# A change to a kernel

A Trainium2 kernel in raw Bass. Each change is traced through the code before it is run; then its result is given, and at the end why.

## The inputs

From the reference program:

~~~python
kernel_name = 'mk_conv_preact_d4_conv_nchw128_r4_27c86f'
~~~

The reference program's inputs, by name, type and shape:

~~~text
x: float32 [2, 32, 64, 64]
L0_conv_mean_table: float32 [16, 16, 32]
L0_conv_std_table: float32 [16, 16, 32]
L0_conv_weight: float32 [1, 32, 1, 1]
L0_conv_bias: float32 [1, 32, 1, 1]
L1_conv_gn_weight: float32 [32]
L1_conv_gn_bias: float32 [32]
L1_conv_w1: float32 [64, 32]
L1_conv_b1: float32 [64]
L1_conv_w2: float32 [32, 64]
L1_conv_b2: float32 [32]
L2_conv_ln_w: float32 [32]
L2_conv_ln_b: float32 [32]
L2_conv_W_in: float32 [128, 32]
L2_conv_conv_w: float32 [64, 4]
L2_conv_conv_b: float32 [64]
L2_conv_W_xproj: float32 [34, 64]
L2_conv_W_dt: float32 [64, 2]
L2_conv_b_dt: float32 [64]
L2_conv_A_log: float32 [64, 16]
L2_conv_D: float32 [64]
L2_conv_W_out: float32 [32, 64]
L3_conv_weight: float32 [32, 288]
L3_conv_offset_w: float32 [18, 32, 3, 3]
L3_conv_mask_w: float32 [9, 32, 3, 3]
~~~

## The kernel

This version passes the check below. Parts that the changes do not touch are left out, as marked.

~~~python
import concourse.bass as bass
import numpy as np
from concourse import mybir
from contextlib import ExitStack
F32 = mybir.dt.float32
BF16 = mybir.dt.bfloat16
U32 = mybir.dt.uint32
ALU = mybir.AluOpType
ACT = mybir.ActivationFunctionType
AX = mybir.AxisListType
P = 128
B, C, H, W = 2, 32, 64, 64
L = H * W
HALF = L // 2
BANK = 512
WP = W + 2
DI = 64
DS = 16
PAIRS = DS // 2
CHUNK = 1024
NCHUNK = L // CHUNK
# ... lines 22 to 28 stand in the diff
GN_EPS = 1e-5
ROUND = 12582912.0
(M_IDENT, M_OWN, M_PRE, M_PAIR, M_CENTER, M_MEAN, M_LAP, M_DOWN, M_UPR, M_UP, M_UP0, M_PICKB) = range(12)
NMAT = 12
# ... lines 33 to 38 left out
W_ONE = 0
# ... lines 40 to 51 left out
class Chain:
    def __init__(self, sem):
        self.sem, self.n, self.loop = sem, 0, 0
    def __call__(self, engine, ins):
        ins.then_inc(self.sem, 1)
        self.n += 1
        engine.wait_ge(self.sem, self.loop + self.n)
# ... lines 59 to 63 left out
def build(nc, x, mats, vecs, wts, bic, anchors, base, sel, out):
    ctx = ExitStack()
    with ctx:
        def sb(name, shape, dt=F32):
            return ctx.enter_context(nc.sbuf_tensor(name, shape, dt))
        def sem(name):
            return ctx.enter_context(nc.semaphore(name))
# ... lines 71 to 74 left out
        PS = ctx.enter_context(nc.psum_tensor("PS", [P, 8, BANK], F32))
        def M(k, rows=slice(0, P), cols=slice(0, P)):
# ... lines 77 to 79 left out
        ident = M(M_IDENT)
        x_half = x.rearrange("b c (h y) w -> b h c (y w)", h=2)
        vchain = Chain(sem("dve_own"))
        def banks(first, n, rows=slice(0, P)):
            return PS[rows, first:first + n, :].rearrange("p b n -> p (b n)")
        def tell(engine, ins, signal, n=1):
            ins.then_inc(signal, 1)
            engine.wait_ge(signal, n)
# ... lines 88 to 96 left out
        def gn_bank_stats(v, q, rows=slice(0, P)):
            vchain(v, nc.vector.bn_stats(st6[rows, q, :], X[rows, q * BANK:(q + 1) * BANK]))
        def gn_partition_stats(v, rows=slice(0, P), banks_done=False):
# ... lines 100 to 106 left out
        def variance(v, n, eps, rows=slice(0, P)):
            pairs = tot[rows, 0:2 * n].rearrange("p (n s) -> p n s", s=2)
# ... lines 109 to 111 left out
        with ExitStack() as stage:
# ... lines 113 to 124 left out
            with nc.Block() as block:
# ... lines 126 to 170 left out
                def _(v):
# ... lines 172 to 197 left out
                    for n in range(4):
                        cols = slice(n * BANK, (n + 1) * BANK)
# ... lines 200 to 204 left out
        with ExitStack() as stage:
            def tile(name, shape, dt=F32):
                return stage.enter_context(nc.sbuf_tensor(name, shape, dt))
            G = tile("G", [P, HALF])
# ... lines 209 to 229 left out
            CMP_FIRST = [0] + [sum(TAPS - e for e in range(1, d)) for d in range(1, TAPS)]
# ... lines 231 to 241 left out
            BELOW = ((1, WP, -1), (1, W + 1, 0), (0, W + 1, 1))
            def below_product(engine, j):
                lo, hi, dx = BELOW[j]
# ... lines 245 to 251 left out
            with nc.Block() as block:
                @block.vector
                def _(v):
# ... lines 255 to 280 left out
                    nc.vector.tensor_tensor(prod[:, 3, 0:W + 1, :], GR[:, 0:W + 1, :], GR[:, 1:W + 2, :], ALU.mult).then_inc(S["prods"], 1)
# ... lines 282 to 295 left out
                    for n, j in enumerate((1, 0, 2)):
                        lo, hi, dx = BELOW[j]
# ... lines 298 to 320 left out
                    for dx in (-1, 0, 1):
                        lo, hi = 1 + dx, W + 1 + dx
# ... lines 323 to 327 left out
                    for dx in (-1, 0, 1):
                        lo, hi = 1 + dx, W + 1 + dx
# ... lines 330 to 359 left out
                    for n in range(4):
                        cols = slice(n * BANK, (n + 1) * BANK)
# ... lines 362 to 393 left out
                def _(pe):
# ... lines 395 to 432 left out
                    for d in range(1, TAPS):
                        n = TAPS - d
                        lo, hi = CMP_FIRST[d] * W, (CMP_FIRST[d] + n) * W
# ... lines 436 to 472 left out
        XN = sb("XN", [P, B, L])
        UZ = sb("UZ", [P, 2 * L])
# ... lines 475 to 484 left out
        def load_tokens(engine, b, h, shifts):
            q = 2 * b + h
            for j in shifts:
                first = h * HALF + 3 - j
# ... lines 489 to 495 left out
        with ExitStack() as stage:
# ... lines 497 to 501 left out
            with nc.Block() as block:
# ... lines 503 to 525 left out
                def _(act):
# ... lines 527 to 540 left out
                    for n in range(4):
                        cols = slice(n * BANK, (n + 1) * BANK)
# ... lines 543 to 547 left out
                def _(v):
# ... lines 549 to 567 left out
                    for n in range(4):
                        cols = slice(n * BANK, (n + 1) * BANK)
                        v.wait_ge(S["rstd_done"], n + 1)
                        nc.vector.tensor_tensor(sq[:, cols], PS[:, n, :], sq[:, cols], ALU.mult).then_inc(S["normed"], 1)
        scratch = sb("scratch", [P, 9 * CHUNK])
# ... lines 573 to 584 left out
        pr = {n: sem("proj_" + n) for n in ("xc_psum", "z_psum", "u_done", "z_done", "dt_psum", "v_ready", "bc_psum",
                                            "hi_done", "r_read", "clamp_done", "exp_done", "log_done", "mid_done", "parts_ready", "delta_ready")}
        sc = {n: sem("scan_" + n) for n in ("b_psum", "c_psum", "b_used", "exp_done", "h_done", "hc_done", "y_done", "y_used",
                                            "dbu_done", "du_done",
                                            "o_psum")}
        l3 = {n: sem("l3_" + n) for n in (
# ... lines 591 to 593 left out
        gathered = [sem(f"gathered{k}") for k in range(SLOTS)]
# ... lines 595 to 597 left out
        resids = [G3_0[:, 0:QUARTER], UZ[:, 0:QUARTER]]
        tabs = [t.rearrange("p (x k c) -> p x k c", k=4, c=C)
# ... lines 600 to 602 left out
        idx_all = sb("idx_all", [P, (B * GROUPS + SLOTS) * TAPS], U32)
        idx_slot = sb("idx_slot", [P, SLOTS, TAPS], U32)
        coef = sb("coef", [P, B * GROUPS, TAPS, 4])
        got = sb("got", [P, SLOTS, TAPS, 4, C])
        got_flat = got[:, :, :, :, :].rearrange("p s t k c -> p (s t k c)")
        log_tmps = [got_flat[:, 0:L], chunk_buffer(4, 4)]
        Bs = [chunk_buffer(1), chunk_buffer(2)]
        dBu = [chunk_buffer(8), got_flat[:, L:L + CHUNK]]
        dus = [chunk_buffer(0), chunk_buffer(4)]
# ... lines 612 to 647 stand in the diff
            nc.vector.tensor_copy(idx_slot[:, slot, :], idx_all[:, bass.ds((G + SLOTS) * TAPS, TAPS)])
            if not isinstance(G, int) or G:
                v.wait_ge(l3["col_done"], G)
            tell(v, nc.vector.tensor_tensor(prodg[:, 0:n, :, :].rearrange("p t k c -> p (t k) c"),
                                            got[:, slot, 0:n, :, :].rearrange("p t k c -> p (t k) c"),
# ... lines 653 to 659 left out
            v.wait_ge(l3["o_psum"], G + 1)
            nc.vector.transpose(colgs[slot][:, 0:n * C], colsum[:, 0:n * C]).then_inc(l3["col_done"], 1)
# ... lines 662 to 665 left out
        def group_multiply(pe, b, G, g, slot):
            n = NEAR if b else TAPS
            pe.wait_ge(l3["col_done"], G + 1)
            pe.wait_ge(l3["o_read"], G + (1 if slot else 2))
            nc.tensor.matmul(group_psum(slot), ident, group_pixels(b, g), start=True, stop=False)
            for t in range(n):
                last = nc.tensor.matmul(group_psum(slot), w3[:, t, :], colgs[slot][:, t * C:t * C + C], start=False, stop=(t == n - 1))
            last.then_inc(l3["o_psum"], 1)
        def group_out(act, b, G, g, slot):
# ... lines 675 to 680 stand in the diff
                if (G - 1) % GROUPS == 0:
                    pe.wait_ge(l3["resid_in"], 64 * (b + 1))
                    pe.wait_ge(l3["w3_in"], 16 * 20)
                group_multiply(pe, b, G - 1, G - 1 - b * GROUPS, (G - 1) % SLOTS)
        def tensor_turn_in_loop(pe, b, G, g, k):
            group_multiply(pe, b, G - 1, g - 1, (k - 1) % SLOTS)
        def scalar_turn(act, G):
            if G >= 1:
                b = (G - 1) // GROUPS
                group_out(act, b, G - 1, G - 1 - b * GROUPS, (G - 1) % SLOTS)
# ... lines 691 to 697 stand in the diff
        def project_delta(v, b, c):
            cols = bass.ds(c * CHUNK, CHUNK)
            v.wait_ge(pr["v_ready"], c + (4 * b + 1))
            v.wait_ge(pr["log_done"], c + (4 * b + 1))
            nc.vector.tensor_tensor(dl[:, cols], dl[:, cols], log_tmps[b][:, cols], ALU.add).then_inc(pr["delta_ready"], 1)
        def project_tensor(pe, b, between=nothing):
# ... lines 704 to 707 left out
            def tokens(n):
                cols = slice(n * BANK, (n + 1) * BANK)
# ... lines 710 to 715 left out
                nc.tensor.matmul(PS[:, n % 2, :], wx[:, :], XN[:, b, cols], start=True, stop=True).then_inc(pr["xc_psum"], 1)
# ... lines 717 to 747 left out
        def project_scalar(act, b, between=nothing):
            def gated(n):
                k = 8 * b + n
                cols = slice(n * BANK, (n + 1) * BANK)
                act.wait_ge(pr["xc_psum"], k + 1)
                nc.scalar.activation(u[:, cols], PS[:, n % 2, :], ACT.Silu, bias=V(V_CB)).then_inc(pr["u_done"], 1)
# ... lines 754 to 762 left out
            def exp(c):
                act.wait_ge(pr["clamp_done"], 4 * b + c + 1)
                cols = slice(c * CHUNK, (c + 1) * CHUNK)
                nc.scalar.activation(log_tmps[b][:, cols], log_tmps[b][:, cols], ACT.Exp).then_inc(pr["exp_done"], 1)
            def log(c):
                act.wait_ge(pr["exp_done"], 4 * b + c + 1)
                cols = slice(c * CHUNK, (c + 1) * CHUNK)
# ... lines 770 to 781 left out
        def project_vector(v, b, between=nothing):
            def preactivation(c):
                cols = slice(c * CHUNK, (c + 1) * CHUNK)
# ... lines 785 to 829 left out
        def add_states(pe, c, j):
            pe.wait_ge(sc["hc_done"], c * PAIRS + (j + 2))
# ... lines 832 to 857 left out
        def gate(v, tok, c):
            v.wait_ge(sc["y_done"], c * PAIRS + (PAIRS + 2))
            nc.vector.tensor_tensor(zy[:, tok], banks(4, 2), zy[:, tok], ALU.mult).then_inc(sc["y_used"], 1)
        def scan_vector(v, i, c, between=nothing):
            tok = bass.ds(i * CHUNK, CHUNK)
            vchain(v, nc.vector.tensor_tensor(du, dl[:, tok], u[:, tok], ALU.mult))
            for j in range(PAIRS):
                s = c * PAIRS + j
                v.wait_ge(sc["b_psum"], s + 1)
                tell(v, nc.vector.tensor_tensor(banks(0, 2), du, banks(0, 2), ALU.mult), sc["b_used"], s + 2)
                v.wait_ge(sc["exp_done"], s + 1)
                v.wait_ge(sc["hc_done"], s + 1)
# ... lines 870 to 872 left out
                v.wait_ge(sc["c_psum"], s + 1)
                v.wait_ge(sc["y_done"], s + 1)
                nc.vector.tensor_tensor(dBC[:, j % 2, :], hs, banks(2, 2), ALU.mult).then_inc(sc["hc_done"], 1)
# ... lines 876 to 888 stand in the diff
                add_states(pe, c, j)
                if c == NCHUNK - 1 and j in (5, 6):
                    output_first(pe, j - 5)
        def copy_b(act, s):
            act.wait_ge(sc["dbu_done"], s + 1)
            act.wait_ge(sc["b_psum"], s + 1)
            nc.scalar.activation(Bs[s % 2], banks(0, 2), ACT.Copy).then_inc(sc["b_used"], 1)
        def helped_scalar(act, c):
            act.wait_ge(pr["delta_ready"], c + 1)
            for j in range(PAIRS):
                s = c * PAIRS + j
# ... lines 900 to 906 stand in the diff
            for j in range(PAIRS):
                s = c * PAIRS + j
                pool.wait_ge(sc["b_used"], s + 2)
                pool.wait_ge(sc["h_done"], s + 1)
                nc.gpsimd.tensor_tensor(dBu[j % 2], dus[c % 2], Bs[j % 2], ALU.mult).then_inc(sc["dbu_done"], 1)
                if c + 1 < NCHUNK:
                    cols = slice((c + 1) * CHUNK, (c + 2) * CHUNK)
                    if j == 2:
                        pool.wait_ge(pr["v_ready"], c + 2)
                        pool.wait_ge(pr["log_done"], c + 2)
                        nc.gpsimd.tensor_tensor(dl[:, cols], dl[:, cols], log_tmps[0][:, cols], ALU.add).then_inc(pr["delta_ready"], 1)
                    if j == 4:
                        pool.wait_ge(pr["delta_ready"], c + 2)
                        nc.gpsimd.tensor_tensor(dus[(c + 1) % 2], dl[:, cols], u[:, cols], ALU.mult).then_inc(sc["du_done"], 1)
        def helped_du(v, c):
            v.wait_ge(pr["delta_ready"], c + 1)
            if c >= 2:
                v.wait_ge(sc["dbu_done"], (c - 1) * PAIRS + 2)
            nc.vector.tensor_tensor(dus[c % 2], dl[:, c * CHUNK:(c + 1) * CHUNK], u[:, c * CHUNK:(c + 1) * CHUNK],
                                    ALU.mult).then_inc(sc["du_done"], 1)
        def helped_vector(v, c):
            for j in range(PAIRS):
# ... lines 929 to 931 left out
                v.wait_ge(sc["hc_done"], s + 1)
# ... lines 933 to 939 left out
                nc.vector.tensor_tensor(dBC[:, j % 2, :], hs, banks(2, 2), ALU.mult).then_inc(sc["hc_done"], 1)
# ... lines 941 to 943 left out
        def output_half(pe, b, h, n):
            q = 2 * b + h
            last = nc.tensor.matmul(PS[32 * q:32 * q + 32, n, :], wt[:, W_OUT:W_OUT + C],
                                    zy[:, h * HALF + n * BANK:h * HALF + (n + 1) * BANK], start=True, stop=True)
# ... lines 948 to 959 stand in the diff
                if n == 2:
                    pe.wait_ge(sc["y_used"], NCHUNK * (b + 1) + 1)
                output_half(pe, b, 1, n)
        def output_vector(v, b, banks_of):
            rows = slice(64 * b, 64 * b + 64)
            for n in banks_of:
                cols = slice(n * BANK, (n + 1) * BANK)
                v.wait_ge(sc["o_psum"], 4 * b + n + 1)
                vchain(v, nc.vector.tensor_tensor(X[rows, cols], X[rows, cols], PS[rows, n, :], ALU.add))
                gn_bank_stats(v, n, rows)
        def prepare(b):
            rows = slice(64 * b, 64 * b + 64)
            n = n_idx = GROUPS * TAPS
            G3, tab = G3s[b], tabs[b]
# ... lines 974 to 981 left out
            def load_image(engine, h):
                for j in range(3):
                    first = W + h * HALF - (j - 1)
                    engine.dma_start(G3[32 * j:32 * j + 32, first:first + HALF],
                                     g4[64 * b + 32 * h:64 * b + 32 * h + 32, :]).then_inc(l3["g3_in"], 16)
            def sync(sp):
# ... lines 988 to 991 left out
                for k, (first, last) in enumerate(((0, W // 2 - 1), (W // 2 - 1, W))):
# ... lines 993 to 995 left out
                    sp.dma_start(tables[b].rearrange("(y x) n -> y x n", y=H)[:, first:last, :].rearrange("y x n -> y (x n)"),
                                 tab[rows, first:last, :, :].rearrange("p x k c -> p (x k c)")).then_inc(l3["table_in"], 16)
                sp.wait_ge(l3["off_psum"], 2 * b + 2)
                for q in range(4):
                    first = 64 * b + 32 * (q // 2)
                    sp.dma_start(resids[b][32 * q:32 * q + 32, :],
                                 X[first:first + 32, q % 2 * QUARTER:q % 2 * QUARTER + QUARTER]).then_inc(l3["resid_in"], 16)
                sp.wait_ge(l3["table_in"], 32 * (b + 1))
            def tensor(pe, between=nothing):
# ... lines 1005 to 1012 left out
                for n in range(2):
                    for q in range(4):
                        for dy in range(3):
                            first = q * QUARTER + n * BANK + dy * W
# ... lines 1017 to 1036 left out
            def vector(v, between=nothing):
# ... lines 1038 to 1054 left out
                nc.vector.tensor_copy(tab[rows, 0:W // 2 - 1, 1, :], tab[rows, 1:W // 2, 0, :]).then_inc(l3["right_ready"], 1)
                v.wait_ge(l3["corner_ready"], 4 * b + 4)
                nc.vector.tensor_copy(tab[rows, W // 2 - 1:W - 1, 1, :], tab[rows, W // 2:W, 0, :]).then_inc(l3["right_ready"], 1)
                for n in range(4):
                    lo, hi = max(16 * n, 1), 16 * n + 16
# ... lines 1060 to 1063 left out
                cols = G3.rearrange("p (y x) -> p y x", x=W)
# ... lines 1065 to 1070 left out
                def positions(half):
                    part = slice(16 * half, 16 * half + 16)
                    v.wait_ge(l3["off_psum"], 2 * b + half + 1)
                    vchain(v, nc.vector.transpose(om[:, part, :].rearrange("p g k -> p (g k)"), PS[:, 4 + half, :]))
                    vchain(v, nc.vector.tensor_tensor(yx[:, part, :], om[:, part, 0:18], bases[:, part, :], ALU.add))
                def corners(half):
# ... lines 1077 to 1083 left out
                    nc.vector.memset(prime[:, 12 + 2 * b + half:13 + 2 * b + half], 0.0).then_inc(l3["idx_ready"], 1)
# ... lines 1085 to 1107 left out
        def dense_fields(v):
            n = GROUPS * TAPS
            pair = scratch[:, HALF + 2 * n:HALF + 4 * n].rearrange("p (g k) -> p g k", k=2 * TAPS)
            y, x = (pair[:, :, 2 * NEAR + s::2] for s in range(2))
# ... lines 1112 to 1210 stand in the diff
            v.wait_ge(l3["resid_in"], 64 * B)
            if half == 0:
                v.wait_ge(l3["o_read"], GROUPS + GROUPS // 2 + 2)
# ... lines 1214 to 1222 stand in the diff
        TURN_AFTER = (0, 2, 3, 5, 7)
        TURNS = len(TURN_AFTER)
        IN_SCAN = 4
        IN_PREPARE = IN_SCAN + NCHUNK * TURNS
# ... lines 1227 to 1229 left out
        with nc.Block() as block:
            @block.sync
            def _(sp):
# ... lines 1233 to 1235 left out
                sp.wait_ge(l3["w3_zero"], 1)
                source = wts[:, W_L3:NW].rearrange("p (r c) -> p r c", c=C)
                for q in range(4):
                    own = slice(32 * q, 32 * q + 32)
                    for odd in range(2):
                        sp.dma_start(w3[own, odd:6:2, own], source[64 * odd:64 * odd + 32, 0:3, :]).then_inc(l3["w3_in"], 16)
                    for t in range(3):
                        sp.dma_start(w3[own, 6 + t, own], source[32 * t:32 * t + 32, 3, :]).then_inc(l3["w3_in"], 16)
# ... lines 1244 to 1246 left out
                for n in range(len(BATCHES)):
                    if n == 4:
                        store(sp, 0, 0, GROUPS)
                    dense_load(sp, n)
# ... lines 1251 to 1268 stand in the diff
                    first = b * GROUPS
                    pool.wait_ge(l3["table_in"], 32 * (b + 1))
                    pool.wait_ge(l3["idx_ready"], 2 * b + 1)
                    for G in range(first, first + SLOTS):
                        group_gather(pool, b, G, G % SLOTS, idx_all[:, G * TAPS:(G + 1) * TAPS])
                    turns = GROUPS // SLOTS - 1
                    with nc.gpsimd.Fori(0, turns) as i:
                        for k in range(SLOTS):
# ... lines 1277 to 1283 stand in the diff
                pe.wait_ge(pr["parts_ready"], 1)
                broadcast(pe, 0, 0, 0, 0, (pr["r_read"], 3))
                pe.wait_ge(pr["parts_ready"], 4)
                broadcast(pe, 0, 1, 0, 0, (sc["b_used"], 2))
# ... lines 1288 to 1296 left out
                with nc.tensor.Fori(0, NCHUNK - 1) as i:
                    scan_tensor(pe, i, i + NCHUNK, lambda k: tensor_turn_in_loop(
                        pe, 0, i * TURNS + (IN_SCAN + k), i * TURNS + (IN_SCAN + k), IN_SCAN + k))
                scan_tensor(pe, NCHUNK - 1, 2 * NCHUNK - 1, lambda k: tensor_turn(pe, IN_PREPARE - TURNS + k), ends=True)
# ... lines 1301 to 1315 stand in the diff
                copy_b(act, 0)
                for c in range(NCHUNK):
                    helped_scalar(act, c)
                prep[0][2](act)
                project_scalar(act, 1, lambda k: scalar_turn(act, k))
                act.wait_ge(pr["delta_ready"], 8)
                with nc.scalar.Fori(0, NCHUNK) as i:
                    scan_scalar(act, i, i + NCHUNK, lambda k: scalar_turn_in_loop(
# ... lines 1324 to 1335 stand in the diff
                for k, (signal, n) in enumerate((
                        (sc["h_done"], 2), (sc["hc_done"], 1), (sc["y_done"], 2), (sc["y_used"], 1), (sc["b_used"], 1),
                        (sc["dbu_done"], 2),
                        (l3["prod_done"], SLOTS), (l3["o_psum"], SLOTS), (l3["o_read"], 2))):
# ... lines 1340 to 1362 left out
                output_vector(v, 1, range(4))
                prep[1][3](v, lambda k: vector_turn(v, IN_PREPARE + k))
                dense_table(v)
                for G in range(IN_PREPARE + 3, B * GROUPS):
# ... lines 1367 to 1378 stand in the diff
    i = np.arange(P)
    m[M_IDENT] = np.eye(P)
    same_channel = i[:, None] % C == i[None, :] % C
# ... lines 1382 to 1402 left out
def _bicubic_weights(out_size, in_size):
# ... lines 1404 to 1406 left out
    at = np.abs((src - i0)[:, None] - np.arange(-1, 3).astype(f)[None, :])
# ... lines 1408 to 1420 left out
    rows = np.zeros((64, HALF), np.float32)
    for h in range(2):
        part = k[:, h * HALF:(h + 1) * HALF]
        rows[h] = part[replaced]
        rows[32 + 16 * h:48 + 16 * h] = part
        rows[32 + 16 * h + replaced] = 0.0
    rows[2] = 1.0
# ... lines 1428 to 1444 left out
def kernel(**inputs):
# ... lines 1446 to 1462 left out
    for q in range(4):
        r = q % 2
        first = W_ONE + 128 * (q // 2) + 64 * r
# ... lines 1466 to 1482 left out
    taps = np.concatenate([a["L3_conv_offset_w"], a["L3_conv_mask_w"]], axis=0)
    for dy in range(3):
        w[0:96, W_OFF + 32 * dy:W_OFF + 32 * dy + 27] = taps[:, :, dy].transpose(2, 1, 0).reshape(96, 27)
    l3 = a["L3_conv_weight"].reshape(C, C, TAPS).transpose(2, 1, 0)
# ... lines 1487 to 1501 left out
~~~

## The check

Each version is built for the chip and then run in the instruction-level simulator with its race detector on. The run must end, and the outputs must be finite and agree with the reference within bounds. A version can fail by a data race, a semaphore race, a deadlock, NaN or inf, wrong values, a read of memory that it has not written, or a refusal by the build. The simulator fills memory that was never written with NaN and refuses most reads of bytes that still belong to an earlier tile. The race detector takes semaphore waits and drains, with what follows from them, as order. Queue order serves between TensorE's matmuls and transposes, except in the row-tile case below; on another engine it does not order a compute instruction's write after an earlier compute instruction's read, whatever the distance. It also counts as data races, when nothing orders them, two engines on one PSUM bank and 32-partition quadrant, reads included; two matmuls from different row tiles of one tiling mode into one bank and quadrant; and two Pool instructions in which different Q7 cores both read or both write the same 16 partitions, the cores being counted from each operand's start partition. A wait on an engine's compute instruction covers its earlier compute instructions. Most reads of SBUF or PSUM bytes last written under another tensor's name are refused, padding included.

## Change 1, to the kernel above

~~~diff
--- before.py
+++ after.py
@@ -22,7 +22,10 @@
 TAPS = 9
 DENSE = 2
 NEAR = TAPS - DENSE
-SLOPES = 5
+ENDING = 2
+SLOPES = 9
+RING = 3
+LAG = 2
 SLOTS = 5
 GROUPS = L // P
 QUARTER = L // 4
@@ -612,36 +615,42 @@
         prodg = sb("prodg", [P, TAPS, 4, C])
         COL = TAPS * C
         colgs = [g[:, k * COL:(k + 1) * COL] for k in range(SLOTS)]
-        colsum = g[:, SLOTS * COL:(SLOTS + 1) * COL]
+        colsum = g[:, SLOTS * COL + 96:(SLOTS + 1) * COL + 96]
         w3 = sb("w3", [P, TAPS, P])
         negy = sb("negy", [P, 1])
         knot = sb("knot", [P, SLOPES])
-        de = {n: sem("dense_" + n) for n in ("iota", "rows_out", "rows_in", "steps_out", "steps_in", "table_done", "absd", "ramps",
+        de = {n: sem("dense_" + n) for n in ("rows_out", "tables_in", "steps_out", "table_done", "ramps",
                                              "prods", "t_psum", "t_used", "sum_psum", "added")}
-        load = [sem(f"dense_load{k}") for k in range(2)]
+        load = [sem(f"dense_load{k}") for k in range(RING)]
         rows_dram = nc.dram_tensor("dense_rows", (4, C, QUARTER), F32, kind="Internal").ap()
-        ramps = [scratch[:, 3072 * k:3072 * k + SLOPES * BANK].rearrange("p (j n) -> p j n", j=SLOPES) for k in range(2)]
-        hats = [scratch[:, 3072 * k + SLOPES * BANK:3072 * (k + 1)] for k in range(2)]
-        picked = scratch[:, 6144:7168].rearrange("p (h n) -> p h n", h=2)
-        steps = scratch[:, 7168:7168 + SLOPES * 8 * C].rearrange("p (j b c) -> p j b c", j=SLOPES, c=C)
-        w3_rows = scratch[:, 8448:8448 + DENSE * C].rearrange("p (d o) -> p d o", o=C)
-        loads = [UZ[:, 1024 + 2048 * k:1024 + 2048 * (k + 1)].rearrange("p (r n) -> p r n", r=4) for k in range(2)]
-        fields = UZ[:, 5120:6144].rearrange("p (g k) -> p g k", k=C)
-        fields_t = UZ[:, 6144:7168]
-        steps_odd = UZ[:, 7168:8192].rearrange("p (j b c) -> p j b c", j=4, c=C)
+        xn_flat = XN[:, :, :].rearrange("p b n -> p (b n)")
+        ramps = [t.rearrange("p (j n) -> p j n", j=SLOPES)
+                 for t in (xn_flat[:, 0:SLOPES * BANK], scratch[:, 0:SLOPES * BANK], scratch[:, SLOPES * BANK:2 * SLOPES * BANK])]
+        hats = [xn_flat[:, 4608 + BANK * k:4608 + BANK * (k + 1)] for k in range(RING)]
+        picked = [xn_flat[:, 6144 + BANK * k:6144 + BANK * (k + 1)] for k in range(2)]
+        loads = [UZ[:, 1024 + 1536 * k:1024 + 1536 * (k + 1)].rearrange("p (r n) -> p r n", r=3) for k in range(RING)]
+        steps_odd = UZ[:, 1024:2048].rearrange("p (j b c) -> p j b c", j=8, c=C)
+        fields_t = UZ[:, 5632:6656]
+        fields = UZ[:, 6656:7680].rearrange("p (g k) -> p g k", k=C)
+        steps = UZ[:, 6656:6656 + SLOPES * 4 * C].rearrange("p (j b c) -> p j b c", j=SLOPES, c=C)
+        w3_rows = UZ[:, 7840:7840 + DENSE * C].rearrange("p (d o) -> p d o", o=C)
         BATCHES = [(half, q, d) for half in (1, 0) for q in range(4) for d in range(DENSE)]
         LAST_BATCH = {half: max(n for n, of in enumerate(BATCHES) if of[0] == half) for half in (0, 1)}
         def near(G):
             return TAPS if G < GROUPS else NEAR
         def landed(G):
             return 16 * sum(near(k) for k in range(G % SLOTS, G + 1, SLOTS))
-        def group_gather(pool, b, G, slot, index):
+        LAST = B * GROUPS - 1
+        ending = gathered[(LAST + 1) % SLOTS]
+        def group_gather(pool, b, G, slot, index, last=False):
             pool.wait_ge(l3["prod_done"], G + 1)
             pool.nop(nofuse=True)
-            for tap in range(NEAR if b else TAPS):
+            n = NEAR if b else TAPS
+            for tap in range(n):
+                landing = ending if last and tap >= n - ENDING else gathered[slot]
                 pool.indirect_dma_start(got[:, slot, tap, :, :].rearrange("p k c -> p (k c)"), None, tables[b],
                                         bass.IndirectOffsetOnAxis(ap=index[:, tap:tap + 1], axis=0)
-                                        ).then_inc(gathered[slot], 16)
+                                        ).then_inc(landing, 16)
         def group_weigh(v, G, slot, arrived, n=TAPS):
             v.wait_ge(gathered[slot], arrived)
             v.nop(nofuse=True)
@@ -675,6 +684,70 @@
             act.wait_ge(l3["o_psum"], G + (SLOTS + 1))
             act.nop(nofuse=True)
             nc.scalar.activation(group_pixels(b, g), group_psum(slot), ACT.Copy).then_inc(l3["o_read"], 1)
+        pairs = [g[:, 2 * COL + k * NEAR * 2 * C:2 * COL + (k + 1) * NEAR * 2 * C].rearrange("p (t s c) -> p t s c", s=2, c=C) for k in range(2)]
+        def pair_psum(m):
+            return PS[:, 6 + m % 2, 0:2 * C]
+        def pair_pixels(m):
+            return resids[1][:, 2 * C * m:2 * C * (m + 1)]
+        def pair_weigh(v, G):
+            n, m, slot = NEAR, (G - GROUPS) // 2, G % SLOTS
+            v.wait_ge(gathered[slot], landed(G))
+            if G + SLOTS < B * GROUPS:
+                nc.vector.tensor_copy(idx_slot[:, slot, :], idx_all[:, (G + SLOTS) * TAPS:(G + SLOTS + 1) * TAPS])
+            v.wait_ge(l3["col_done"], G)
+            tell(v, nc.vector.tensor_tensor(prodg[:, 0:n, :, :].rearrange("p t k c -> p (t k) c"),
+                                            got[:, slot, 0:n, :, :].rearrange("p t k c -> p (t k) c"),
+                                            coef[:, G, 0:n, :].rearrange("p t k -> p (t k)").unsqueeze(2).to_broadcast([P, n * 4, C]),
+                                            ALU.mult), l3["prod_done"], G + (SLOTS + 1))
+            tell(v, nc.vector.tensor_tensor(prodg[:, 0:n, 0:2, :].rearrange("p t k c -> p t (k c)"),
+                                            prodg[:, 0:n, 0:2, :].rearrange("p t k c -> p t (k c)"),
+                                            prodg[:, 0:n, 2:4, :].rearrange("p t k c -> p t (k c)"), ALU.add), l3["rows_done"], G + 1)
+            tell(v, nc.vector.tensor_tensor(colsum[:, 0:n * C].rearrange("p (t c) -> p t c", c=C), prodg[:, 0:n, 0, :], prodg[:, 0:n, 1, :],
+                                            ALU.add), l3["sum_done"], G + 1)
+            v.wait_ge(l3["o_psum"], 2 * m + 35)
+            nc.vector.transpose(pairs[m % 2][:, :, G % 2, :], colsum[:, 0:n * C].rearrange("p (t c) -> p t c", c=C)).then_inc(l3["col_done"], 1)
+        def last_weigh(v):
+            G, m, slot = LAST, GROUPS // 2 - 1, LAST % SLOTS
+            v.wait_ge(l3["col_done"], G)
+            v.wait_ge(l3["o_psum"], 2 * m + 35)
+            for k, (taps, landing, arrived) in enumerate((
+                    (slice(0, NEAR - ENDING), gathered[slot], landed(G) - 16 * ENDING),
+                    (slice(NEAR - ENDING, NEAR), ending, landed(LAST + 1 - SLOTS) + 16 * ENDING))):
+                n, cols = taps.stop - taps.start, slice(taps.start * C, taps.stop * C)
+                v.wait_ge(landing, arrived)
+                tell(v, nc.vector.tensor_tensor(prodg[:, taps, :, :].rearrange("p t k c -> p (t k) c"),
+                                                got[:, slot, taps, :, :].rearrange("p t k c -> p (t k) c"),
+                                                coef[:, G, taps, :].rearrange("p t k -> p (t k)").unsqueeze(2).to_broadcast([P, n * 4, C]),
+                                                ALU.mult), l3["prod_done"], G + (SLOTS + 1) + k)
+                tell(v, nc.vector.tensor_tensor(prodg[:, taps, 0:2, :].rearrange("p t k c -> p t (k c)"),
+                                                prodg[:, taps, 0:2, :].rearrange("p t k c -> p t (k c)"),
+                                                prodg[:, taps, 2:4, :].rearrange("p t k c -> p t (k c)"), ALU.add), l3["rows_done"], G + 1 + k)
+                tell(v, nc.vector.tensor_tensor(colsum[:, cols].rearrange("p (t c) -> p t c", c=C), prodg[:, taps, 0, :], prodg[:, taps, 1, :],
+                                                ALU.add), l3["sum_done"], G + 1 + k)
+                nc.vector.transpose(pairs[m % 2][:, taps, G % 2, :], colsum[:, cols].rearrange("p (t c) -> p t c", c=C)
+                                    ).then_inc(l3["col_done"], 1)
+        def last_multiply(pe):
+            m = GROUPS // 2 - 1
+            pe.wait_ge(l3["o_read"], 2 * m + 32)
+            nc.tensor.matmul(pair_psum(m), ident, pair_pixels(m), start=True, stop=False)
+            pe.wait_ge(l3["col_done"], LAST + 1)
+            for t in range(NEAR):
+                if t == NEAR - ENDING:
+                    pe.wait_ge(l3["col_done"], LAST + 2)
+                last = nc.tensor.matmul(pair_psum(m), w3[:, t, :], pairs[m % 2][:, t, :, :].rearrange("p s c -> p (s c)"),
+                                        start=False, stop=(t == NEAR - 1))
+            last.then_inc(l3["o_psum"], 2)
+        def pair_multiply(pe, m):
+            pe.wait_ge(l3["col_done"], GROUPS + 2 * m + 2)
+            pe.wait_ge(l3["o_read"], max(33, 2 * m + 32))
+            nc.tensor.matmul(pair_psum(m), ident, pair_pixels(m), start=True, stop=False)
+            for t in range(NEAR):
+                last = nc.tensor.matmul(pair_psum(m), w3[:, t, :], pairs[m % 2][:, t, :, :].rearrange("p s c -> p (s c)"),
+                                        start=False, stop=(t == NEAR - 1))
+            last.then_inc(l3["o_psum"], 2)
+        def pair_out(act, m):
+            act.wait_ge(l3["o_psum"], GROUPS + 2 * m + 2 + SLOTS)
+            nc.scalar.activation(pair_pixels(m), pair_psum(m), ACT.Copy).then_inc(l3["o_read"], 2)
         def tensor_turn(pe, G):
             if G >= 1:
                 b = (G - 1) // GROUPS
@@ -691,7 +764,11 @@
         def scalar_turn_in_loop(act, b, G, g, k):
             group_out(act, b, G - 1, g - 1, (k - 1) % SLOTS)
         def vector_turn(v, G):
-            if G < B * GROUPS:
+            if G == LAST:
+                last_weigh(v)
+            elif G >= GROUPS:
+                pair_weigh(v, G)
+            else:
                 group_weigh(v, G, G % SLOTS, landed(G), near(G))
         def nothing(k):
             pass
@@ -876,13 +953,13 @@
                 if j in TURN_AFTER:
                     between(TURN_AFTER.index(j))
             gate(v, tok, c)
-        LAST = NCHUNK * PAIRS
+        STEPS = NCHUNK * PAIRS
         def helped_tensor(pe, c):
             for j in range(PAIRS):
                 s = c * PAIRS + j
-                if s + 1 < LAST:
+                if s + 1 < STEPS:
                     broadcast(pe, c, j + 1, 1, 2, (sc["hc_done"], s + 2))
-                if s + 3 < LAST:
+                if s + 3 < STEPS:
                     broadcast(pe, c, j + 3, 0, 0, (sc["b_used"], s + 4))
                 if j == 0:
                     start_y(pe, c, c)
@@ -900,7 +977,7 @@
                 act.wait_ge(sc["h_done"], s + 2)
                 nc.scalar.activation(banks(6, 2), dl[:, c * CHUNK:(c + 1) * CHUNK], ACT.Exp,
                                      scale=negA[:, j:j + 1]).then_inc(sc["exp_done"], 1)
-                if s + 1 < LAST:
+                if s + 1 < STEPS:
                     copy_b(act, s + 1)
         def helped_gpsimd(pool, c):
             pool.wait_ge(sc["du_done"], c + 1)
@@ -948,12 +1025,12 @@
             if h == 1:
                 last.then_inc(sc["o_psum"], 1)
         def output_first(pe, n):
-            pe.wait_ge(sc["b_used"], LAST + 1)
+            pe.wait_ge(sc["b_used"], STEPS + 1)
             pe.wait_ge(sc["y_used"], NCHUNK)
             for h in range(2):
                 output_half(pe, 0, h, n)
         def output_tensor(pe, b):
-            pe.wait_ge(sc["hc_done"], LAST * (b + 1) + 1)
+            pe.wait_ge(sc["hc_done"], STEPS * (b + 1) + 1)
             for n in range(2 - 2 * b, 4):
                 output_half(pe, b, 0, n)
             for n in range(2 - 2 * b, 4):
@@ -1112,99 +1189,93 @@
             msk = scratch[:, HALF + 6 * n:HALF + 7 * n].rearrange("p (g k) -> p g k", k=TAPS)[:, :, NEAR:]
             blk = fields_t[:, 0:GROUPS * DENSE].rearrange("p (g d) -> p g d", d=DENSE)
             def row(r):
-                return fields[:, :, r:10 * DENSE:10]
-            vchain(v, nc.vector.memset(fields[:, :, 10 * DENSE:], 0.0))
-            vchain(v, nc.vector.tensor_scalar(blk, x, 0.125, 0.5, ALU.mult, ALU.subtract))
-            vchain(v, nc.vector.tensor_scalar(blk, blk, 0.0, 7.0, ALU.max, ALU.min))
+                return fields[:, :, r:6 * DENSE:6]
+            vchain(v, nc.vector.memset(fields[:, :, 6 * DENSE:], 0.0))
+            vchain(v, nc.vector.tensor_scalar(blk, x, 0.0625, 0.5, ALU.mult, ALU.subtract))
+            vchain(v, nc.vector.tensor_scalar(blk, blk, 0.0, 3.0, ALU.max, ALU.min))
             vchain(v, nc.vector.tensor_scalar(blk, blk, ROUND, None, ALU.add))
             vchain(v, nc.vector.tensor_scalar(blk, blk, ROUND, None, ALU.subtract))
             vchain(v, nc.vector.tensor_copy(row(0), y))
-            vchain(v, nc.vector.scalar_tensor_tensor(row(1), blk, -8.0, x, ALU.mult, ALU.add))
-            for k in range(8):
+            vchain(v, nc.vector.scalar_tensor_tensor(row(1), blk, -16.0, x, ALU.mult, ALU.add))
+            for k in range(4):
                 vchain(v, nc.vector.scalar_tensor_tensor(row(2 + k), blk, float(k), msk, ALU.is_equal, ALU.mult))
             nc.vector.transpose(fields_t, fields[:, :, :].rearrange("p g k -> p (g k)")).then_inc(de["rows_out"], 1)
         def dense_table(v):
-            tab, up, lo = tabs[1], slice(64, P), slice(0, 64)
-            for j in range(4):
-                last = nc.vector.tensor_tensor(steps_odd[up, j, :, :], tab[up, 2 * j + 1:W:8, 0, :], tab[up, 2 * j:W:8, 0, :], ALU.subtract)
-            last.then_inc(de["steps_out"], 1)
-            nc.vector.tensor_copy(steps[up, 0, :, :], tab[up, 0:W:8, 0, :])
-            for j in range(1, 4):
-                nc.vector.tensor_tensor(steps[up, j, :, :], tab[up, 2 * j:W:8, 0, :], tab[up, 2 * j - 1:W:8, 0, :], ALU.subtract)
-            nc.vector.tensor_tensor(steps[up, 4, 0:7, :], tab[up, 8:W:8, 0, :], tab[up, 7:W - 8:8, 0, :], ALU.subtract)
-            nc.vector.tensor_scalar(steps[up, 4, 7, :], tab[up, W - 1, 0, :], -1.0, None, ALU.mult)
+            at = tabs[1][64:P, :, 0, :].rearrange("p (b j s) c -> p s j b c", b=4, s=2)
+            up = slice(64, P)
+            nc.vector.tensor_tensor(steps_odd[up, :, :, :], at[:, 1], at[:, 0], ALU.subtract).then_inc(de["steps_out"], 1)
+            v.wait_ge(de["rows_out"], 1)
+            nc.vector.tensor_copy(steps[up, 0, :, :], at[:, 0, 0])
+            nc.vector.tensor_tensor(steps[up, 1:8, :, :], at[:, 0, 1:8], at[:, 1, 0:7], ALU.subtract)
+            nc.vector.tensor_tensor(steps[up, 8, 0:3, :], at[:, 0, 0, 1:4], at[:, 1, 7, 0:3], ALU.subtract)
+            nc.vector.tensor_scalar(steps[up, 8, 3, :], at[:, 1, 7, 3], -1.0, None, ALU.mult)
             nc.vector.tensor_reduce(w3_rows, w3[:, NEAR:TAPS, :].rearrange("p t (q o) -> p t o q", q=4), AX.X, ALU.add
                                     ).then_inc(de["table_done"], 1)
         def dense_first(sp):
             sp.wait_ge(de["rows_out"], 1)
-            sp.dma_start(rows_dram.rearrange("q k n -> (q k) n"), fields_t).then_inc(de["rows_in"], 16)
-            sp.wait_ge(de["steps_out"], 1)
-            sp.dma_start(steps[0:64, 0:4, :, :].rearrange("p j b c -> p (j b c)"),
-                         steps_odd[64:P, :, :, :].rearrange("p j b c -> p (j b c)")).then_inc(de["steps_in"], 16)
-            sp.wait_ge(de["rows_in"], 16)
+            sp.dma_start(rows_dram.rearrange("q k n -> (q k) n"), fields_t).then_inc(de["tables_in"], 16)
+            sp.wait_ge(de["table_done"], 1)
+            sp.dma_start(steps[0:64, 0:8, :, :].rearrange("p j b c -> p (j b c)"),
+                         steps_odd[64:P, :, :, :].rearrange("p j b c -> p (j b c)")).then_inc(de["tables_in"], 16)
+            sp.wait_ge(de["tables_in"], 32)
         def dense_load(sp, n):
             half, q, d = BATCHES[n]
-            k, cols = n % 2, slice(half * BANK, (half + 1) * BANK)
-            if n >= 2:
-                sp.wait_ge(de["ramps"], 6 * (n - 1))
-                sp.wait_ge(de["t_used"], 2 * (n - 1))
-            sp.dma_start(loads[k][:, 0:2, :], rows_dram[q, 10 * d:10 * d + 2, cols].partition_broadcast(P)).then_inc(load[k], 16)
+            k, cols = n % RING, slice(half * BANK, (half + 1) * BANK)
+            if n >= RING:
+                sp.wait_ge(de["ramps"], (SLOPES + 2) * (n - RING + 1))
+                sp.wait_ge(de["t_used"], n - RING + 1)
+            sp.dma_start(loads[k][:, 0:2, :], rows_dram[q, 6 * d:6 * d + 2, cols].partition_broadcast(P)).then_inc(load[k], 16)
             for i in range(4):
-                sp.dma_start(loads[k][32 * i:32 * i + 32, 2:4, :],
-                             rows_dram[q, 10 * d + 2 + i:10 * d + 10:4, cols].partition_broadcast(32)).then_inc(load[k], 16)
+                sp.dma_start(loads[k][32 * i:32 * i + 32, 2, :], rows_dram[q, 6 * d + 2 + i, cols].partition_broadcast(32)).then_inc(load[k], 16)
         def dense_scalar(act, n):
-            k, up = n % 2, slice(64, P)
+            k, up = n % RING, slice(64, P)
             if n == 0:
-                act.wait_ge(de["iota"], 4)
-            act.wait_ge(load[k], 80 * (n // 2 + 1))
-            if n >= 2:
-                act.wait_ge(de["t_psum"], 2 * (n - 1))
-            nc.scalar.activation(hats[k], loads[k][:, 0, :], ACT.Abs, bias=negy[:, 0:1]).then_inc(de["absd"], 1)
+                act.wait_ge(l3["w3_zero"], 5)
+                act.wait_ge(de["table_done"], 1)
+                act.wait_ge(l3["table_in"], 32 * B)
+            act.wait_ge(load[k], 80 * (n // RING + 1))
+            if n >= RING:
+                act.wait_ge(de["t_psum"], n - RING + 1)
+            nc.scalar.activation(hats[k], loads[k][:, 0, :], ACT.Abs, bias=negy[:, 0:1]).then_inc(de["ramps"], 1)
             nc.scalar.activation(ramps[k][:, 0, :], loads[k][:, 1, :], ACT.Relu, bias=knot[:, 0:1]).then_inc(de["ramps"], 1)
-            act.wait_ge(de["absd"], n + 1)
+            act.wait_ge(de["ramps"], (SLOPES + 2) * n + 1)
             nc.scalar.activation(hats[k], hats[k], ACT.Relu, bias=1.0, scale=-1.0).then_inc(de["ramps"], 1)
             for j in range(1, SLOPES):
                 rows = up if j == SLOPES - 1 else slice(0, P)
                 nc.scalar.activation(ramps[k][rows, j, :], loads[k][rows, 1, :], ACT.Relu, bias=knot[rows, j:j + 1]).then_inc(de["ramps"], 1)
         def dense_weights(v, n):
-            k, up = n % 2, slice(64, P)
+            k, up = n % RING, slice(64, P)
             for j in range(SLOPES):
                 rows = up if j == SLOPES - 1 else slice(0, P)
-                v.wait_ge(de["ramps"], 6 * n + 2 + j)
+                v.wait_ge(de["ramps"], (SLOPES + 2) * n + 3 + j)
                 nc.vector.scalar_tensor_tensor(ramps[k][rows, j, :], ramps[k][rows, j, :], 1.0, hats[k][rows, :],
                                                ALU.min, ALU.mult).then_inc(de["prods"], 1)
         def dense_sample(pe, n):
-            k, up = n % 2, slice(64, P)
+            k, up = n % RING, slice(64, P)
             if n == 0:
-                pe.wait_ge(de["table_done"], 1)
-                pe.wait_ge(de["steps_in"], 16)
+                pe.wait_ge(de["tables_in"], 32)
                 pe.wait_ge(l3["below_in"], 4 * B)
                 pe.wait_ge(l3["below_ready"], 4 * B)
-            else:
-                pe.wait_ge(de["t_used"], max(2 * (n - 1), 1))
-            for h in range(2):
-                for j in range(SLOPES):
-                    rows = up if j == SLOPES - 1 else slice(0, P)
-                    if h == 0:
-                        pe.wait_ge(de["prods"], SLOPES * n + j + 1)
-                    last = nc.tensor.matmul(PS[:, 2 * k + h, :], steps[rows, j, 4 * h:4 * h + 4, :].rearrange("p b c -> p (b c)"),
-                                            ramps[k][rows, j, :], start=(j == 0), stop=(j == SLOPES - 1))
-                last.then_inc(de["t_psum"], 1)
+            if n >= 4:
+                pe.wait_ge(de["t_used"], n - 3)
+            for j in range(SLOPES):
+                rows = up if j == SLOPES - 1 else slice(0, P)
+                pe.wait_ge(de["prods"], SLOPES * n + j + 1)
+                last = nc.tensor.matmul(PS[:, n % 4, :], steps[rows, j, :, :].rearrange("p b c -> p (b c)"),
+                                        ramps[k][rows, j, :], start=(j == 0), stop=(j == SLOPES - 1))
+            last.then_inc(de["t_psum"], 1)
         def dense_pick(v, n):
-            k = n % 2
-            v.wait_ge(load[k], 80 * (n // 2 + 1))
-            if n:
-                v.wait_ge(de["sum_psum"], n)
-            for h in range(2):
-                v.wait_ge(de["t_psum"], 2 * n + h + 1)
-                nc.vector.tensor_tensor(picked[:, h, :], PS[:, 2 * k + h, :], loads[k][:, 2 + h, :], ALU.mult).then_inc(de["t_used"], 1)
+            k = n % RING
+            v.wait_ge(load[k], 80 * (n // RING + 1))
+            if n >= 2:
+                v.wait_ge(de["sum_psum"], n - 1)
+            v.wait_ge(de["t_psum"], n + 1)
+            nc.vector.tensor_tensor(picked[n % 2], PS[:, n % 4, :], loads[k][:, 2, :], ALU.mult).then_inc(de["t_used"], 1)
         def dense_sum(pe, n):
             half, q, d = BATCHES[n]
-            for h in range(2):
-                pe.wait_ge(de["t_used"], 2 * n + h + 1)
-                last = nc.tensor.matmul(PS[32 * q:32 * q + 32, 4 + half, :], w3_rows[:, d, :], picked[:, h, :],
-                                        start=(d == 0 and h == 0), stop=(d == DENSE - 1 and h == 1))
-            last.then_inc(de["sum_psum"], 1)
+            pe.wait_ge(de["t_used"], n + 1)
+            nc.tensor.matmul(PS[32 * q:32 * q + 32, 4 + half, :], w3_rows[:, d, :], picked[n % 2],
+                             start=(d == 0), stop=(d == DENSE - 1)).then_inc(de["sum_psum"], 1)
         def dense_add(v, half):
             cols = slice(half * BANK, (half + 1) * BANK)
             v.wait_ge(de["sum_psum"], LAST_BATCH[half] + 1)
@@ -1214,9 +1285,8 @@
             nc.vector.tensor_tensor(resids[1][:, cols], resids[1][:, cols], PS[:, 4 + half, :], ALU.add).then_inc(de["added"], 1)
         def store(sp, b, first, last):
             sp.wait_ge(l3["o_read"], GROUPS * b + last + 2)
-            for q in range(4):
-                sp.dma_start(out[b].rearrange("c y x -> c (y x)")[:, q * QUARTER + 32 * first:q * QUARTER + 32 * last],
-                             resids[b][32 * q:32 * q + 32, 32 * first:32 * last]).then_inc(l3["out_dma"], 16)
+            sp.dma_start(out[b].rearrange("c y x -> c (y x)").rearrange("c (q n) -> q c n", q=4)[:, :, 32 * first:32 * last],
+                         resids[b][:, 32 * first:32 * last]).then_inc(l3["out_dma"], 16)
         FIRST_TURN, LAST_TURN = 30, 62
         def batches_after(G):
             return [n for n in range(len(BATCHES)) if FIRST_TURN + n * (LAST_TURN - FIRST_TURN) // len(BATCHES) == G]
@@ -1251,18 +1321,18 @@
                 sp.wait_ge(de["added"], 2)
                 store(sp, 1, 0, EARLY)
                 store(sp, 1, EARLY, GROUPS)
-                sp.wait_ge(l3["out_dma"], 16 * 4 * 3)
+                sp.wait_ge(l3["out_dma"], 16 * 3)
             @block.gpsimd
             def _(pool):
                 nc.gpsimd.memset(w3[:, :, :], 0.0).then_inc(l3["w3_zero"], 1)
                 pool.wait_ge(l3["w3_zero"], 1)
                 for s, rows in enumerate((slice(64, P), slice(0, 64))):
                     nc.gpsimd.iota(negy[rows, :], [[0, 1]], base=0, channel_multiplier=-1,
-                                   allow_small_or_imprecise_dtypes=True).then_inc(de["iota"], 1)
-                    pool.wait_ge(de["iota"], 2 * s + 1)
+                                   allow_small_or_imprecise_dtypes=True).then_inc(l3["w3_zero"], 1)
+                    pool.wait_ge(l3["w3_zero"], 2 * s + 2)
                     nc.gpsimd.iota(knot[rows, :], [[-2, SLOPES]], base=1 - s, channel_multiplier=0,
-                                   allow_small_or_imprecise_dtypes=True).then_inc(de["iota"], 1)
-                    pool.wait_ge(de["iota"], 2 * s + 2)
+                                   allow_small_or_imprecise_dtypes=True).then_inc(l3["w3_zero"], 1)
+                    pool.wait_ge(l3["w3_zero"], 2 * s + 3)
                 for c in range(NCHUNK):
                     helped_gpsimd(pool, c)
                 for b in range(B):
@@ -1277,7 +1347,7 @@
                             slot = (first + k) % SLOTS
                             group_gather(pool, b, i * SLOTS + (first + SLOTS + k), slot, idx_slot[:, slot, :])
                     for G in range(first + SLOTS * (turns + 1), first + GROUPS):
-                        group_gather(pool, b, G, G % SLOTS, idx_slot[:, G % SLOTS, :])
+                        group_gather(pool, b, G, G % SLOTS, idx_slot[:, G % SLOTS, :], last=(G == LAST))
             @block.tensor
             def _(pe):
                 project_tensor(pe, 0)
@@ -1301,15 +1371,25 @@
                 output_tensor(pe, 1)
                 prep[1][1](pe, lambda k: tensor_turn(pe, IN_PREPARE + k))
                 for G in range(IN_PREPARE + 3, B * GROUPS + 1):
-                    if G - 1 == GROUPS + GROUPS // 2:
-                        pe.wait_ge(de["added"], 1)
-                    tensor_turn(pe, G)
+                    if G <= GROUPS:
+                        tensor_turn(pe, G)
+                    elif G % 2 == 0:
+                        m = (G - GROUPS) // 2 - 1
+                        if m == 0:
+                            pe.wait_ge(l3["resid_in"], 64 * B)
+                        if m == GROUPS // 4:
+                            pe.wait_ge(de["added"], 1)
+                        if G == B * GROUPS:
+                            last_multiply(pe)
+                        else:
+                            pair_multiply(pe, m)
                     for n in batches_after(G):
                         dense_sample(pe, n)
-                        if n:
-                            dense_sum(pe, n - 1)
+                        if n >= LAG:
+                            dense_sum(pe, n - LAG)
                     if G == LAST_TURN:
-                        dense_sum(pe, len(BATCHES) - 1)
+                        for n in range(len(BATCHES) - LAG, len(BATCHES)):
+                            dense_sum(pe, n)
             @block.scalar
             def _(act):
                 project_scalar(act, 0)
@@ -1324,12 +1404,13 @@
                         act, 0, i * TURNS + (IN_SCAN + k), i * TURNS + (IN_SCAN + k), IN_SCAN + k))
                 prep[1][2](act, lambda k: scalar_turn(act, IN_PREPARE + k))
                 for G in range(IN_PREPARE + 3, B * GROUPS + 1):
-                    scalar_turn(act, G)
+                    if G <= GROUPS:
+                        scalar_turn(act, G)
+                    elif G % 2 == 0:
+                        pair_out(act, (G - GROUPS) // 2 - 1)
                     for n in batches_after(G):
-                        if n == 0:
-                            dense_scalar(act, 0)
-                        if n + 1 < len(BATCHES):
-                            dense_scalar(act, n + 1)
+                        for k in range(0 if n == 0 else n + 2, min(n + 3, len(BATCHES))):
+                            dense_scalar(act, k)
             @block.vector
             def _(v):
                 nc.vector.memset(idx_all[:, GROUPS * TAPS:], 0)
@@ -1367,12 +1448,13 @@
                     vector_turn(v, G)
                     for n in batches_after(G):
                         dense_weights(v, n)
-                        if n:
-                            dense_pick(v, n - 1)
-                        if n - 1 == LAST_BATCH[1]:
+                        if n >= LAG:
+                            dense_pick(v, n - LAG)
+                        if n - LAG == LAST_BATCH[1] + 1:
                             dense_add(v, 1)
                     if G == LAST_TURN:
-                        dense_pick(v, len(BATCHES) - 1)
+                        for n in range(len(BATCHES) - LAG, len(BATCHES)):
+                            dense_pick(v, n)
                         dense_add(v, 0)
 def _square_constants():
     m = np.zeros((NMAT, P, P), np.float32)
~~~

### Trace

1. Hunks in order. Constants: SLOPES 5→9, RING=3, LAG=2, ENDING=2. Buffers: `colsum` moves by 96; `de` loses `iota`, `absd`, `rows_in`, `steps_in`; ramps, hats and `picked` move into `XN`/`scratch`, tables into `UZ`. `group_gather` can send the last two taps to `ending`. New pair functions use banks 6 and 7, `g` and `resids[1]`. `vector_turn` branches; `LAST` becomes `STEPS` in the scan. Dense fields, table, load, scalar, weights, sample, pick and sum go to 4 blocks of 16. `store` is one DMA; the `out_dma` target becomes 48. The iotas count on `w3_zero`. The PE, ACT and Vector end loops issue pairs and lagged sums.

2. `g` ranges. COL = 288, pair k occupies 576+448k, so 576..1024 and 1024..1472; `colsum` is 1536..1824. Does pair 0 overwrite live `colgs`? It covers slot 2 and part of slot 3, last used by groups 27 and 28. The Vector wait is `2 * m + 35` = 35, which with the 5 primed counts means groups 0..29 are multiplied. Pair 1 touches slots 3 and 4 and waits for 37, group 31 done. m=2 waits for 39, pair 0 done (37+2). The middle m=8 waits for 51, pair 6 done. Closed. The width of `g` is left out.

3. Pair PSUM. m=0 is bank 6 and waits `o_read` 33: two primes plus groups 0..30, so group 30 in slot 0 has been read. m=1 waits for 34, group 31 read. m=2 waits for 36, pair 0 read. m=15 waits for 62, pair 13 read. `pair_out(m)` waits `o_psum` 39+2m, exactly pair m's completion. The start flag clears the `has_written` bits of the whole bank here, not its data, and only one pair is in it. The bank of `group_psum` is left out; the existing waits fit alternation by slot.

4. `col_done`. Pair m waits for 34+2m, groups through 33+2m. Last: 64 after the first five taps, 65 after the final two; PE waits match. `prod_done` is 69 then 70 for group 63. The two parts use disjoint taps of `prodg` and `colsum`.

5. Index rows. Group 58 copies indices for 63 (63 < 64), and the gather for 63 waits `prod_done` 64 = 58+6, which covers that earlier copy. Groups 59..63 copy nothing. Closed.

6. The ending semaphore. `ending = gathered[(LAST + 1) % SLOTS]` = `gathered[4]`; group 63's own slot is 3. `gathered[4]` also belongs to groups 4, 9, ..., 54, 59. Group 59's seven taps bring it to `landed(59)`, and Vector at group 59 does `v.wait_ge(gathered[slot], landed(G))`. Can group 63's two extra increments arrive before that wait is met honestly?
The gather for 63 is gated by `pool.wait_ge(l3["prod_done"], G + 1)` = 64. Group 58's product gives 64, and group 59's gives 65. Thus Pool may issue 63 as soon as Vector has multiplied group 58, before Vector has passed its wait for group 59.

7. Does something else order group 59's landing before 63's issue? Pool issued 59 after `prod_done` 60, then 60, 61 and 62, with no wait on any `gathered` semaphore. The Pool waits between concern groups 55, 56, 57 and 58, in slots 0 to 3. None covers the transfers of 59. Pool queue order remains, but the Trainium skill's DMA page says nothing orders DMAs across the 16 engines, and that two in-flight DMAs sharing a semaphore let the later one's early engine completions fill the count for the earlier. The wait for `landed(59)` can then pass on sixteenths of taps 5 and 6 of group 63 while a share of group 59 is missing. The ordinary use has no such overlap: group 64 on slot 4 would have waited for 65. `last_weigh`'s wait for `landed(59) + 32` is the full total and is sound; the fault is at the wait of group 59.

8. Dense ring. Does `dense_scalar(n)` reuse ramps early? It waits `t_psum` n-2, batch n-3 sampled, and that sample waited on all its products. n=3 waits for 1, n=8 for 6, n=15 for 13. `ramps` totals 11 per batch: hat Abs 1, slope 0 makes 2, hat Relu 3, then slopes 1..8. Slope 0's product waits for 3, slope 8's for 11. Closed.

9. Load reuse: n waits `ramps` 11(n-2) and `t_used` n-2, pick n-3 done. `picked[n%2]` waits `sum_psum` n-1, sum n-2. Bank n%4 waits `t_used` n-3, pick n-4. All match. Can it deadlock? ACT at turn n blocks on load n+2, needing pick n-1, done by Vector at turn n+1, G = 32+2n. Vector there needs ramps n+1 (ACT turn n-1) and pair n-2 multiplied, whose reads ACT has already issued. It proceeds. At G=50 PE waits `added` 1; Vector adds after pick 8 and needs sum 7, issued by PE at G=48. Closed.

10. Spaces. XN: ramps 0..4608, hats to 6144, picks to 7168 of 8192. Scratch: two times 4608 = 9216 exactly. UZ: loads 1024..5632, `fields_t` to 6656, `steps` 6656..7808 over `fields`, after `rows_out`. `steps_odd` is read by a DMA whose arrival (`tables_in` 32) precedes the loads. Lower rows of slope 8 are never read, since samples take `up`. Knots are 1-2j above and -2j below, matching the even and odd steps; masks 2..5 match four blocks.

11. `w3_zero` counts 1, 2, 3, 4, 5 serially, and the sync wait for 1 is met only by the memset. `out_dma`: three stores, 48. The store moves [128, n] against [4, 32, n], equal in count; whether the builder takes the shapes is not shown.

12. Weighing. Pair hand-offs, ring counts and the table arithmetic close. The only ordering left open is `gathered[4]`: increments from group 63 are unordered against Vector's wait for group 59, a structural flaw on every schedule that a detector of semaphore order should report. Stale reads of `got` would be its consequence. The forecast is a semaphore race.

Verdict before the run: it fails with a semaphore race (chance of passing: 24 in 100).

### Result

The version failed with a semaphore race.

~~~text
SemaphoreRace: Pool (I-1745) increments semaphore 240:gathered4 from 1536 to 1552 and is not ordered after DVE (I-5754)'s wait for it >= 1536, which can be met by Pool (I-1632) (incremented it to 1440), Pool (I-1635) (incremented it to 1456), Pool (I-1638) (incremented it to 1472), Pool (I-1641) (incremented it to 1488), Pool (I-1644) (incremented it to 1504), Pool (I-1647) (incremented it to 1520), Pool (I-1650) (incremented it to 1536) and also by Pool (I-1635) (incremented it to 1456), Pool (I-1638) (incremented it to 1472), Pool (I-1641) (incremented it to 1488), Pool (I-1644) (incremented it to 1504), Pool (I-1647) (incremented it to 1520), Pool (I-1650) (incremented it to 1536) and this update: on hardware the wait may pass after either.
~~~

## Trying a fix

Steps 6 and 7 found this. The 1536 is `landed(59)` on `gathered4`; the Pool increment from 1536 to 1552 is an ending tap of group 63, unordered after Vector's wait. The two ending taps need a semaphore of their own; an added Pool wait would hold them back.

~~~diff
--- before.py
+++ after.py
@@ -642,5 +642,5 @@
             return 16 * sum(near(k) for k in range(G % SLOTS, G + 1, SLOTS))
         LAST = B * GROUPS - 1
-        ending = gathered[(LAST + 1) % SLOTS]
+        ending = sem("gathered_ending")
         def group_gather(pool, b, G, slot, index, last=False):
             pool.wait_ge(l3["prod_done"], G + 1)
@@ -713,5 +713,5 @@
             for k, (taps, landing, arrived) in enumerate((
                     (slice(0, NEAR - ENDING), gathered[slot], landed(G) - 16 * ENDING),
-                    (slice(NEAR - ENDING, NEAR), ending, landed(LAST + 1 - SLOTS) + 16 * ENDING))):
+                    (slice(NEAR - ENDING, NEAR), ending, 16 * ENDING))):
                 n, cols = taps.stop - taps.start, slice(taps.start * C, taps.stop * C)
                 v.wait_ge(landing, arrived)
~~~

The new semaphore starts at 0 and receives only two increments of 16, so the wait for 32 needs both taps, and no wait for group 59 can count them. The risk is the semaphore total: the change cut `de` from 13 to 10 and raised `load` from 2 to 3, so one more stays below the passing kernel. Slot 3 still receives the five taps its wait expects. A second fault behind the first remains possible, but the other printed counts close. Chance of passing: 88 in 100.

The patched version passed the check.

The run confirms that the patched version passes the check; it was not run on a chip. The patch cures the fault: the two ending taps now count on a semaphore that group 59's wait never reads. It adds no order and gives up one semaphore, no overlap. A Pool wait for `prod_done` 65 before those taps is another place to mend, untested, and would hold them behind group 59's product.

## Why change 1 failed

The rule is in the message and in the Trainium skill's DMA page: in-flight DMAs that share a semaphore let a later one's completions fill the count that a wait expects of an earlier one. Before the change, each group's gather counted on its own slot, behind the product that followed that slot's last wait. A chip is exposed too: Vector could read stale bytes of `got` in slot 4, though this kernel was not run on one.

The trace in hindsight. Steps 6 and 7 decided it, and both hold. Recounted, `landed(59)` is six groups of nine taps and six of seven, 96 × 16 = 1536, and the Pool waits of gathers 60 to 63 are met by the products of groups 55 to 58. The pass of the patched version settles that the pair hand-offs, ring counts, spaces and the single store DMA satisfy the check. Left-out lines stood behind the width of `g` in step 2 and the bank of `group_psum` in step 3; whether the builder takes the store's shapes, in step 11, was open until the run. Step 12 named no second fault, and none showed.

To carry over. When a change sends some DMAs to a semaphore borrowed from another slot, check that the slot's last ordinary wait has passed, or that every increment which that wait counts has arrived, before those DMAs can be issued; a correct final total on the borrowed semaphore does not protect the earlier wait.
